# A change to a kernel

A Trainium2 kernel in raw Bass. Each change is traced through the code before it is run; then its result is given, and at the end why.

## The inputs

From the reference program:

~~~python
kernel_name = 'mk_cond_resid_d1_seqx_r2_73e926'
_drawn_inputs = setup_inputs
def setup_inputs(seed: int=0):
    np.random.seed(seed)
    _w = jnp.asarray
    def _rec_inputs():
        import jax
        import jax.numpy as jnp
        _rk = jax.random.key(seed)
        x = 0.0001044 + 1 * jax.random.normal(jax.random.fold_in(_rk, 1), (16, 512, 512), jnp.float32)
        _lenS = 512 - jax.random.randint(jax.random.fold_in(_rk, 7), (16,), 0, max(1, 512 // 4) + 1, jnp.int32)
        _lenS2 = 512 - jax.random.randint(jax.random.fold_in(_rk, 8), (16,), 0, max(1, 512 // 4) + 1, jnp.int32)
        cond_1024 = 0.00141218 + 0.997886 * jax.random.normal(jax.random.fold_in(_rk, 11), (16, 512), jnp.float32)
        return (x, cond_1024)
    x, cond_1024 = _rec_inputs()
    def _L0_cond_setup():
        import jax, jax.numpy as jnp
        import numpy as np
        B, T, C = (64, 256, 512)
        key = jax.random.key(seed)
        ks = jax.random.split(key, 17)
        s_in = 1.0 / np.sqrt(C)
        def lin(kw, kb, fan_in):
            s = 1.0 / np.sqrt(fan_in)
            W = jax.random.uniform(kw, (C, fan_in), jnp.float32, -s, s)
            b = jax.random.uniform(kb, (C,), jnp.float32, -s, s)
            return (W, b)
        Wxz, bxz = lin(ks[0], ks[1], C)
        Whz, bhz = lin(ks[2], ks[3], C)
        Wxr, bxr = lin(ks[4], ks[5], C)
        Whr, bhr = lin(ks[6], ks[7], C)
        Wxh, bxh = lin(ks[8], ks[9], C)
        Whh, bhh = lin(ks[10], ks[11], C)
        Whq, bhq = lin(ks[12], ks[13], C)
        X = jax.random.normal(ks[14], (B, T, C), jnp.float32)
        h0 = jax.random.normal(ks[15], (B, C), jnp.float32)
        return {'X': X, 'h0': h0, 'Wxz': Wxz, 'bxz': bxz, 'Whz': Whz, 'bhz': bhz, 'Wxr': Wxr, 'bxr': bxr, 'Whr': Whr, 'bhr': bhr, 'Wxh': Wxh, 'bxh': bxh, 'Whh': Whh, 'bhh': bhh, 'Whq': Whq, 'bhq': bhq}
    _L0_cond_all = _L0_cond_setup()
    _L0_cond_in = {k: v for k, v in _L0_cond_all.items() if k in ('Wxz', 'bxz', 'Whz', 'bhz', 'Wxr', 'bxr', 'Whr', 'bhr', 'Wxh', 'bxh', 'Whh', 'bhh', 'Whq', 'bhq')}
    del _L0_cond_all
    return {'x': x, 'cond_1024': cond_1024, 'L0_cond_Wxz': _L0_cond_in['Wxz'], 'L0_cond_bxz': _L0_cond_in['bxz'], 'L0_cond_Whz': _L0_cond_in['Whz'], 'L0_cond_bhz': _L0_cond_in['bhz'], 'L0_cond_Wxr': _L0_cond_in['Wxr'], 'L0_cond_bxr': _L0_cond_in['bxr'], 'L0_cond_Whr': _L0_cond_in['Whr'], 'L0_cond_bhr': _L0_cond_in['bhr'], 'L0_cond_Wxh': _L0_cond_in['Wxh'], 'L0_cond_bxh': _L0_cond_in['bxh'], 'L0_cond_Whh': _L0_cond_in['Whh'], 'L0_cond_bhh': _L0_cond_in['bhh'], 'L0_cond_Whq': _L0_cond_in['Whq'], 'L0_cond_bhq': _L0_cond_in['bhq']}
def setup_inputs(seed=0):
    import zlib
    import numpy as np
    out = dict(_drawn_inputs(seed))
    spreads = {}
    factors = {'cond_1024': 3.353,
     'L0_cond_bxz': 22.801,
     'L0_cond_Whz': 4.098,
     'L0_cond_bhz': 24.378,
     'L0_cond_Wxr': 8.0,
     'L0_cond_bxr': 200.0,
     'L0_cond_Whr': 8.0,
     'L0_cond_bhr': 200.0,
     'L0_cond_bxh': 4.701,
     'L0_cond_bhh': 4.614}
    for name, (base, spread) in spreads.items():
        noise = np.random.default_rng([zlib.crc32(name.encode()), seed]).standard_normal(out[name].shape)
        drawn = base * np.exp(spread * noise) if base else spread * noise
        out[name] = jnp.asarray(drawn.astype(out[name].dtype))
    for name, factor in factors.items():
        out[name] = (out[name] * factor).astype(out[name].dtype)
    return out
~~~

## The kernel

This version passes the check below. Parts that the changes do not touch are left out, as marked.

~~~python
from contextlib import ExitStack
import concourse.bass as bass
from concourse import mybir
F32 = mybir.dt.float32
ALU = mybir.AluOpType
ACT = mybir.ActivationFunctionType
P = 128
G = 4
Q = 32
B = 16
C = G * P
R, Z, H = range(3)
PARTS = [(0, 1), (1, 2), (2, 4)]
N = len(PARTS)
BLOCK = 96
HALF = 2 * BLOCK
COLS = 2 * HALF
X_OF = {1: 4, 2: 5, 3: 3, 4: 6, 5: 0, 6: 1, 7: 2}
W_OF = {1: 4, 2: 5, 3: 6, 4: 3, 5: 0, 6: 1, 7: 2}
X_RAW = {(0, 0): 0, (0, 1): 1, (1, 1): 2, (1, 0): 3}
W_RAW = {(0, 0): 0, (1, 0): 1, (1, 1): 2, (0, 1): 3}
FIRST, SECOND = (1, 2, 4), (5, 6, 7, 3)
PLACE = {b: n for n, b in enumerate(FIRST + SECOND)}
V0, V1, U1, T1, T2, T3, T4 = 4, 5, 6, 0, 1, 2, 3
def gru(nc, x_t, x_res, h0, w_x, w_h, w_q, b_gate, b_out, out):
    turns = x_t.shape[0]
    pairs = 4 * turns
    half = G // 2
    YW = P // 2
    with ExitStack() as ctx:
        def sb(name, shape):
            return ctx.enter_context(nc.sbuf_tensor(name, shape, F32))
        def bank(name):
            return ctx.enter_context(nc.psum_tensor(name, [P, 512], F32))
        def sem(name):
            return ctx.enter_context(nc.semaphore(name))
# ... lines 37 to 76 left out
        a_bank = bank("a_bank")
        b_bank = bank("b_bank")
        c_bank = bank("c_bank")
        d_bank = bank("d_bank")
# ... lines 81 to 85 left out
        wq_loaded = sem("wq_loaded")
# ... lines 87 to 100 left out
        x_loaded = sem("x_loaded")
        s_ready = {n: sem(f"s{n}_ready") for n in range(1, 5)}
        x_sub_made = sem("x_sub_made")
        p1a_done, p2a_done, p3a_done, p4a_done, p5a_done, p6a_done, p7a_done = (
            sem(f"p{a}a_done") for a in range(1, 8))
        p1d_done, p2d_done, p3d_done, p4d_done, p5d_done, p6d_done, p7d_done = (
            sem(f"p{a}d_done") for a in range(1, 8))
        a_started, d_started = sem("a_started"), sem("d_started")
        b_put_a, c_put_a, b_put_d, c_put_d = (sem(n) for n in ("b_put_a", "c_put_a", "b_put_d", "c_put_d"))
        b_started_a, b_started_d = sem("b_started_a"), sem("b_started_d")
        p5a_out, p5d_out = sem("p5a_out"), sem("p5d_out")
        z11a_out, z12a_out, z21a_out, z22a_out = (sem(n) for n in ("z11a_out", "z12a_out", "z21a_out", "z22a_out"))
        z11d_out, z12d_out, z21d_out, z22d_out = (sem(n) for n in ("z11d_out", "z12d_out", "z21d_out", "z22d_out"))
# ... lines 114 to 117 left out
        u_put = [sem("u_put0"), sem("u_put1")]
        v_put = [sem("v_put0"), sem("v_put1")]
        kept_ready = sem("kept_ready")
        q_filled = sem("q_filled")
        y_filled = sem("y_filled")
        yt_ready = [sem(f"yt{n}_ready") for n in range(1, 5)]
        bias_q_ready = sem("bias_q_ready")
        ys13_ready = sem("ys13_ready")
        ys2_ready = sem("ys2_ready")
        ys4_ready = sem("ys4_ready")
# ... lines 128 to 132 left out
        q16_copied = sem("q16_copied")
        q167_ready = sem("q167_ready")
        yv_a_put = sem("yv_a_put")
        y_u_put = sem("y_u_put")
        yv_b_put = sem("yv_b_put")
        y_loaded = [sem("y_loaded0"), sem("y_loaded1")]
        y_projected = sem("y_projected")
# ... lines 140 to 148 left out
        reset_ready = [sem(f"reset_ready{h}") for h in range(N)]
        state_ready = [sem(f"state_ready{h}") for h in range(N)]
        block = ctx.enter_context(nc.Block())
        Q16_AT, Q5_AT, Q7_AT, Y_AT = 0, YW, 2 * YW, (3 * YW, 3 * YW + P)
        RH = 2 * P
        def flat(t):
            return t.rearrange("p m b -> p (m b)")
        def gate_rows(g, par, rows):
            if g == Z:
                return v_bank[rows, P * par:P * (par + 1)]
            at = 0 if g == R else P
            return u_bank[par][rows, at:at + P]
        def gate_part(g, par, a, b):
            if g == Z:
                return v_bank[:, P * par + Q * a:P * par + Q * b]
            at = 0 if g == R else P
            return u_bank[par][:, at + Q * a:at + Q * b]
        def state_before(c):
            par, s = divmod(c, 2)
            return states[:, 1 - par, :, 2 * B:3 * B] if s == 0 else states[:, par, :, B:2 * B]
        def w_block(slot, j, l):
            return w_all[:, slot].rearrange("p (j t l c) -> p j t l c", j=2, t=G, l=2)[:, j, :, l, :]
        def w_summed(n, slot):
            return w_sub[:, n - 1, slot].rearrange("p (t c) -> p t c", t=G)
        def turn_loop(eng, turn):
            turn(0)
            turn(1)
            with eng.Fori(2, turns - 2) as n:
                turn(n)
            turn(turns - 2, begins=False)
            turn(turns - 1, ends=False, begins=False)
        @block.sync
        def _(sp):
            def load_x(k):
                sp.dma_start(x_all[:, 4:8], x_t[k + 2]).then_inc(x_loaded, 16)
            def load_res(k, par):
                sp.dma_start(y_io[:, par], x_res[k]).then_inc(y_loaded[par], 16)
            def store(k, par):
                sp.wait_ge(y_added, k + 1)
                sp.dma_start(out[k], y_io[:, par]).then_inc(stored[par], 16)
            def turn(n, ends=True, begins=True):
                first = isinstance(n, int) and n == 0
                for odd in range(2):
                    i = 2 * n + odd
                    if odd == 0 and begins and not first:
                        sp.wait_ge(x_sub_made, 4 * n)
                        sp.wait_ge(p4a_done, n)
                        load_x(n)
                    if not first:
                        for par in range(2):
                            sp.wait_ge(stored[par], 16 * (i - 1))
                            load_res(2 * i - 2 + par, par)
                    if not first or odd == 1:
                        for par in range(2):
                            store(2 * i - 2 + par, par)
            sp.dma_start(x_plain[:, 0, 0:2], x_t[0][:, 0:2]).then_inc(x_first_loaded, 16)
            sp.dma_start(w_all[:, 4:6], w_x[:, 0:2]).then_inc(wx_loaded[0], 16)
            sp.dma_start(h0_in[:], h0).then_inc(h0_loaded, 16)
            sp.dma_start(w_all[:, 6:8], w_x[:, 2:4]).then_inc(wx_loaded[1], 16)
            sp.dma_start(x_plain[:, 0, 2:4], x_t[0][:, 2:4]).then_inc(x_second_loaded, 16)
            for g in range(3):
                sp.dma_start(wh[g][:], w_h[g]).then_inc(wh_loaded[g], 16)
            sp.dma_start(x_plain[:, 1], x_t[1]).then_inc(x_rest_loaded, 16)
            load_x(0)
            sp.wait_ge(wh_loaded[Z], 16)
            sp.dma_start(wq[:], w_q).then_inc(wq_loaded, 16)
            sp.dma_start(bias_out[:], b_out).then_inc(bias_out_loaded, 16)
            load_res(0, 0)
            load_res(1, 1)
            turn_loop(sp, turn)
            for par in range(2):
                sp.wait_ge(stored[par], 16 * (2 * turns - 1))
                load_res(pairs - 2 + par, par)
            for par in range(2):
                store(pairs - 2 + par, par)
            for par in range(2):
                sp.wait_ge(stored[par], 32 * turns)
        @block.gpsimd
        def _(pool):
            def output_biases():
                pool.wait_ge(bias_out_loaded, 16)
                nc.gpsimd.tensor_copy(bias_q[:, 0:YW], bias_out[:, 0:YW])
                nc.gpsimd.tensor_tensor(bias_q[:, YW:2 * YW], bias_out[:, YW:P], bias_out[:, 0:YW], ALU.subtract)
                nc.gpsimd.memset(bias_q[:, 2 * YW:3 * YW], 0.0).then_inc(bias_q_ready, 1)
# ... lines 233 to 264 left out
            def combine(op, made, z, x, k):
                pool.wait_ge(made, 7 * k + op - 1) if op > 1 or not isinstance(k, int) or k > 0 else None
                of = {1: (x(0, 0), z(1), z(2)), 2: (z(6), z(1), z(6)), 3: (z(3), z(5), z(3)),
                      4: (x(0, 1), z(6), z(3)), 5: (z(7), z(6), z(7)), 6: (x(1, 0), z(7), z(4)),
                      7: (x(1, 1), z(7), z(5))}[op]
                nc.gpsimd.tensor_tensor(*of, ALU.add).then_inc(made, 1)
            def part(i, l, row=None, cols=None):
                at = HALF * cols + BLOCK * l
                if row is None:
                    return x_parts[:].rearrange("p (a i) c -> p a i c", a=2)[:, :, i, at:at + BLOCK]
                return x_parts[:, 2 * row + i, at:at + BLOCK]
            def combine_11(op, k):
                if op == 1:
                    pool.wait_ge(z11a_out, k + 1)
                    wait_put(v_put[0], 2 * (k + 1))
                elif op == 2:
                    pool.wait_ge(z11d_out, k + 1)
                elif op == 6:
                    wait_put(v_put[1], 2 * (k + 1))
                combine(op, made_11, lambda b: z_of[:, 0, PLACE[b]], lambda i, l: part(i, l, 0, 0), k)
            def combine_21(op, k):
                if op == 1:
                    pool.wait_ge(z21a_out, k + 1)
                    wait_put(v_put[0], 2 * (k + 1) + 1)
                elif op == 2:
                    pool.wait_ge(z21d_out, k + 1)
                elif op == 6:
                    wait_put(v_put[1], 2 * (k + 1) + 1)
                combine(op, made_21, lambda b: z_of[:, 2, PLACE[b]], lambda i, l: part(i, l, 1, 0), k)
# ... lines 294 to 305 left out
            def wait_put(put, count):
                pool.wait_ge(put, count)
            def after_state(t):
                pool.wait_ge(state_ready[N - 1], t + 1)
            def after_sums(i):
                pool.wait_ge(ys4_ready, i + 1)
            def after_reset(t):
                pool.wait_ge(reset_ready[N - 1], t + 1)
            def after_kept(t):
                pool.wait_ge(kept_ready, t + 1)
            def w_t3(m):
                at = slice(m * G * BLOCK, (m + 1) * G * BLOCK)
                nc.gpsimd.tensor_tensor(w_all[:, T3, at], w_all[:, U1, at], w_all[:, 7, at], ALU.subtract
                                        ).then_inc(t_ready[T3], 1)
            def w_sub3(slot):
                if slot in t_ready:
                    pool.wait_ge(t_ready[slot], 4 if slot == T3 else 2 if slot == T4 else 1)
                nc.gpsimd.tensor_tensor(w_summed(3, slot), w_block(slot, 1, 1), w_block(slot, 0, 1), ALU.subtract
                                        ).then_inc(w_sub3_made, 1)
# ... lines 325 to 444 left out
        def _(pe):
            def x_products(to, a, blocks, only=None):
                x, w = X_OF[a], W_OF[a]
                x_raw = x_all[:, x].rearrange("p (i j q) -> p i j q", i=2, j=2)
                for at, b in enumerate(blocks):
                    if only is not None and at not in only:
                        continue
                    of = {1: x_raw[:, 0, 0], 2: x_raw[:, 0, 1], 4: x_raw[:, 1, 1], 3: x_sub[:, 3, x],
                          5: x_sub[:, 0, x], 6: x_sub[:, 1, x], 7: x_sub[:, 2, x]}[b]
                    by = {1: lambda: w_block(w, 0, 0), 2: lambda: w_block(w, 1, 0), 3: lambda: w_block(w, 1, 1),
                          4: lambda: w_summed(4, w), 5: lambda: w_summed(1, w), 6: lambda: w_summed(2, w),
                          7: lambda: w_summed(3, w)}[b]()
                    for j in range(G):
                        mm = nc.tensor.matmul(to[Q * j:Q * (j + 1), BLOCK * at:BLOCK * (at + 1)], of, by[:, j, :],
                                              start=False, stop=True, skip_group_check=True)
                return mm
# ... lines 461 to 475 left out
            def plain_to_gates(q):
                par = q % 2
                plain(q, lambda rows, lo, hi: u_bank[par][rows, lo:hi], 0, RH)
                plain(q, lambda rows, lo, hi: v_bank[rows, P * par + lo - RH:P * par + hi - RH], RH, P)
            def plain_to(q, to):
                plain(q, lambda rows, lo, hi: to[rows, lo:hi], 0, COLS).then_inc(plain_done, 1)
            def y_product(at, of, w):
                for m in range(half):
                    for j in range(G):
                        mm = nc.tensor.matmul(y_bank[Q * j:Q * (j + 1), at:at + YW], of(m), w(m, j), start=False,
                                              stop=(m == half - 1), skip_group_check=True)
                return mm
            def state(par, part):
                return lambda m: states[:, par, part * half + m, B:3 * B]
            def state_sum(n):
                return lambda m: h_sum[n][:, m, :]
            def wq_part(part, col):
                return lambda m, j: wq[:, part * half + m, P * j + col:P * j + col + YW]
            def wq_of(n):
                return lambda m, j: wq_sum[n - 1][:, m, YW * j:YW * (j + 1)]
            def q1():
                y_product(Q16_AT, state(0, 0), wq_part(0, 0)).then_inc(q1_done, 1)
            def q2():
                y_product(Y_AT[0], state(0, 1), wq_part(1, 0)).then_inc(q2_done, 1)
            def q3():
                y_product(Y_AT[0] + YW, state_sum(4), wq_part(1, YW)).then_inc(q34_done, 1)
            def q4():
                y_product(Y_AT[1], state(1, 1), wq_of(4))
            def q5():
                y_product(Q5_AT, state_sum(1), wq_of(1)).then_inc(q57_done, 1)
            def q6():
                y_product(Q16_AT, state_sum(2), wq_of(2)).then_inc(q6_done, 1)
            def q7():
                y_product(Q7_AT, state_sum(3), wq_of(3))
            def project_y(par):
                to, at = ((a_bank, 0), (y_bank, Y_AT[1]))[par]
                for m in range(G):
                    for h, (a, _) in enumerate(PARTS):
                        if m == a:
                            pe.wait_ge(state_ready[h], 2 * pairs - 1 + 2 * par)
                    for j in range(G):
                        mm = nc.tensor.matmul(to[Q * j:Q * (j + 1), at:at + P],
                                              states[:, par, m, B:3 * B], wq[:, m, P * j:P * (j + 1)], start=False,
                                              stop=(m == G - 1), skip_group_check=True)
                return mm
            def recur(g, t, c):
                par, s = divmod(c, 2)
                if isinstance(t, int) and t == 0:
                    pe.wait_ge(wh_loaded[g], 16)
                for m in range(G):
                    for h, (a, _) in enumerate(PARTS):
                        if m == a and g == R:
                            pe.wait_ge(state_ready[h], t + 1)
                        if m == a and g == H:
                            pe.wait_ge(reset_ready[h], t + 1)
                    if g == H:
                        of = reset_state[:, m, B:2 * B] if s == 0 else reset_state[:, m, :]
                    else:
                        of = state_before(c)[:, m] if s == 0 else states[:, par, m, 0:2 * B]
                    rows = B if s == 0 else 2 * B
                    for j in range(G):
                        mm = nc.tensor.matmul(gate_rows(g, par, slice(Q * j, Q * j + rows)), of,
                                              wh[g][:, m, P * j:P * (j + 1)], start=False,
                                              stop=(m == G - 1), skip_group_check=True)
                mm.then_inc(pre_done[g], 1)
            def half_turn(i, t, x_gap, first=False, end=False):
                for c in range(4):
                    par, s = divmod(c, 2)
                    if s == 0 and not (first and par == 0):
                        if first:
                            pass
                        else:
                            pe.wait_ge(u_put[par], i)
                    recur(R, t + c, c)
                    if first and c == 0:
                        plain_to(2, a_bank)
                    if s == 0 and not first:
                        pe.wait_ge(v_put[par], i)
                    recur(Z, t + c, c)
                    if first and c == 0:
                        plain_to(3, b_bank)
                    if c == 0:
                        pe.wait_ge(ys2_ready, i + 1)
                        q6()
                    elif c == 1:
                        pe.wait_ge(q16_copied, i + 1)
                        q7()
                    elif c == 2:
                        if end:
                            pe.wait_ge(yv_b_put, i)
                        else:
                            pe.wait_ge(q_filled, i + 1)
                        q4()
                    elif not end:
                        pe.wait_ge(yv_a_put, i + 1)
                        q2()
                    recur(H, t + c, c)
                    x_gap(c)
                    if c == 1:
                        pe.wait_ge(yt_ready[0], 2)
                        q5()
                    elif c == 2:
                        pe.wait_ge(ys4_ready, i + 1)
                        pe.wait_ge(wq_loaded, 16)
                        q3()
                        if not end:
                            q1()
                    elif c == 3 and end:
                        pe.wait_ge(y_filled, 2)
                        project_y(0).then_inc(y_projected, 1)
            def plain_gap(c):
                if c == 0:
                    pe.wait_ge(x_rest_loaded, 16)
                elif c >= 2:
                    pe.wait_ge(bank_ready, c - 1)
                plain_to(4 + c, (c_bank, d_bank, a_bank, b_bank)[c])
            def batch_begins(c, n):
                if c == 0:
                    pe.wait_ge(a_started, n + 1)
                    pe.wait_ge(x_loaded, 16 * (n + 1))
                    pe.wait_ge(w_sub_made, 3)
                    x_products(a_bank, 1, FIRST).then_inc(p1a_done, 1)
                elif c == 1:
                    pe.wait_ge(b_put_a, n + 1)
                    pe.wait_ge(s_ready[2], n + 1)
                    pe.wait_ge(w_sub_made, 9)
                    x_products(a_bank, 6, FIRST).then_inc(p6a_done, 1)
                    x_products(b_bank, 2, FIRST).then_inc(p2a_done, 1)
                elif c == 2:
                    pe.wait_ge(c_put_a, n + 1)
                    pe.wait_ge(s_ready[3], n + 1)
                    pe.wait_ge(s_ready[4], n + 1)
                    pe.wait_ge(w_sub_made, 15)
                    x_products(a_bank, 7, FIRST).then_inc(p7a_done, 1)
                    x_products(c_bank, 3, FIRST, (0, 1))
                else:
                    x_products(c_bank, 3, FIRST, (2,)).then_inc(p3a_done, 1)
                    pe.wait_ge(b_started_a, n + 1)
                    pe.wait_ge(w_sub_made, 18)
                    x_products(b_bank, 5, FIRST).then_inc(p5a_done, 1)
                    pe.wait_ge(d_started, n + 1)
                    pe.wait_ge(x_sub_made, 4 * n + 4)
                    pe.wait_ge(w_sub3_made, 1)
                    x_products(d_bank, 1, SECOND).then_inc(p1d_done, 1)
            def batch_goes_on(c, n):
                if c == 0:
                    pe.wait_ge(z22a_out, n + 1)
                    x_products(a_bank, 4, FIRST).then_inc(p4a_done, 1)
                    pe.wait_ge(b_put_d, n + 1)
                    pe.wait_ge(w_sub3_made, 5)
                    x_products(d_bank, 6, SECOND).then_inc(p6d_done, 1)
                elif c == 1:
                    x_products(b_bank, 2, SECOND).then_inc(p2d_done, 1)
                    pe.wait_ge(c_put_d, n + 1)
                    x_products(d_bank, 7, SECOND, (0,))
                elif c == 2:
                    x_products(d_bank, 7, SECOND, (1, 2, 3)).then_inc(p7d_done, 1)
                    x_products(c_bank, 3, SECOND, (0,))
                else:
                    x_products(c_bank, 3, SECOND, (1, 2, 3)).then_inc(p3d_done, 1)
                    pe.wait_ge(b_started_d, n + 1)
                    pe.wait_ge(w_sub3_made, 6)
                    x_products(b_bank, 5, SECOND).then_inc(p5d_done, 1)
            def batch_ends(n):
                pe.wait_ge(z22d_out, n)
                pe.wait_ge(w_sub3_made, 7)
                x_products(d_bank, 4, SECOND).then_inc(p4d_done, 1)
            def batch_gap(c, n, later):
                with pe.If(later):
                    with pe.If_lt(pe.to_reg(n), turns - 2):
                        batch_goes_on(c, n)
                with pe.Else():
                    if c == 0:
                        with pe.If(n):
                            batch_ends(n)
                    with pe.If_lt(pe.to_reg(n), turns - 2):
                        batch_begins(c, n)
            pe.wait_ge(zeros_ready, 1)
            for j in range(G):
                nc.tensor.matmul(y_bank[Q * j:Q * (j + 1), :], zeros[:, 0:Q], zeros[:], start=True, stop=True)
            pe.wait_ge(ones_ready, 1)
            pe.wait_ge(bias_loaded, 16)
            for to, at, cols in ((b_bank, 0, COLS), (u_bank[0], 0, RH), (v_bank, RH, RH), (u_bank[1], 0, RH),
# ... lines 659 to 666 left out
            pe.wait_ge(wx_loaded[1], 16)
            plain_to_gates(0)
            plain_to_gates(1)
            pe.wait_ge(x_second_loaded, 16)
            pe.wait_ge(bias_ready, 1)
            pe.wait_ge(sums_zeroed, 2)
            half_turn(0, 0, plain_gap, first=True)
            with pe.Fori(0, turns - 1) as n:
                with pe.Fori(0, 2) as later:
                    half_turn(2 * n + 1 + later, 8 * n + 4 + 4 * later, lambda c: batch_gap(c, n, later))
            half_turn(2 * turns - 1, 8 * turns - 4, lambda c: None, end=True)
            project_y(1).then_inc(y_projected, 1)
        @block.scalar
        def _(act):
            def fill_q():
                nc.scalar.copy(y_bank[:, 0:3 * YW], bias_q[:]).then_inc(q_filled, 1)
            def copy_q1(i):
                act.wait_ge(q1_done, i + 1)
                nc.scalar.copy(y_bank[:, Y_AT[0]:Y_AT[0] + YW], y_bank[:, Q16_AT:Q16_AT + YW]).then_inc(yv_a_put, 1)
            def put_u(par, values):
                nc.scalar.copy(u_bank[par][:, 0:RH], values[:, 0:RH]).then_inc(u_put[par], 1)
            def put_v(par, values):
                nc.scalar.copy(v_bank[:, P * par:P * (par + 1)], values[:, RH:COLS]).then_inc(v_put[par], 1)
            def x_part(p, n):
                row, i = divmod(p, 2)
                if isinstance(n, int) and n < 2:
                    act.wait_ge(plain_out, 4 * n + p - 1)
                    return x_first[:, 4 * n + p - 2]
                act.wait_ge(made_x2, 7 * (n - 2) + (7 if i else 4))
                act.wait_ge(made_21 if row else made_11, 7 * (n - 2) + (7 if i else 4))
                return x_parts[:, p]
            def keep_plain(q):
                act.wait_ge(plain_done, q - 1)
                of = (c_bank, d_bank, a_bank, b_bank)[q % 4]
                nc.scalar.copy(x_first[:, q - 2], of[:, 0:COLS]).then_inc(plain_out, 1)
            n_first, n_second = 3 * BLOCK, 4 * BLOCK
            def start_a(k):
                if not isinstance(k, int) or k > 0:
                    act.wait_ge(z21a_out, k)
                nc.scalar.copy(a_bank[:, 0:n_first], start_of[:, 0, 0:n_first]).then_inc(a_started, 1)
            def start_d(k):
                if not isinstance(k, int) or k > 0:
                    act.wait_ge(z21d_out, k)
                nc.scalar.copy(d_bank[:, 0:n_second], start_of[:, 1]).then_inc(d_started, 1)
            def start_b_a(k):
                act.wait_ge(z11a_out, k + 1)
                nc.scalar.copy(b_bank[:, 0:n_first], start_of[:, 2, 0:n_first]).then_inc(b_started_a, 1)
            def start_b_d(k):
                act.wait_ge(z11d_out, k + 1)
                nc.scalar.copy(b_bank[:, 0:n_second], start_of[:, 3]).then_inc(b_started_d, 1)
            def a_to_b(k):
                act.wait_ge(p1a_done, k + 1)
                if not isinstance(k, int) or k > 0:
                    act.wait_ge(p5d_out, k)
                nc.scalar.copy(b_bank[:, 0:n_first], a_bank[:, 0:n_first]).then_inc(b_put_a, 1)
            def a_to_c(k):
                act.wait_ge(p6a_done, k + 1)
                if not isinstance(k, int) or k > 0:
                    act.wait_ge(z12d_out, k)
                nc.scalar.copy(c_bank[:, 0:n_first], a_bank[:, 0:n_first]).then_inc(c_put_a, 1)
            def d_to_b(k):
                act.wait_ge(p1d_done, k + 1)
                act.wait_ge(p5a_out, k + 1)
                nc.scalar.copy(b_bank[:, 0:n_second], d_bank[:, 0:n_second]).then_inc(b_put_d, 1)
            def d_to_c(k):
                act.wait_ge(p6d_done, k + 1)
                act.wait_ge(z12a_out, k + 1)
                nc.scalar.copy(c_bank[:, 0:n_second], d_bank[:, 0:n_second]).then_inc(c_put_d, 1)
            def z_place(z, blocks):
                at = 0 if blocks == n_first else 3
                return z_of[:, z, at:at + blocks // BLOCK].rearrange("p b c -> p (b c)")
            def z11_first(k):
                act.wait_ge(p2a_done, k + 1)
                if not isinstance(k, int) or k > 0:
                    act.wait_ge(made_11, 7 * k)
                nc.scalar.copy(z_place(0, n_first), b_bank[:, 0:n_first]).then_inc(z11a_out, 1)
            def z11_second(k):
                act.wait_ge(p2d_done, k + 1)
                nc.scalar.copy(z_place(0, n_second), b_bank[:, 0:n_second]).then_inc(z11d_out, 1)
            def z21_first(k):
                act.wait_ge(p4a_done, k + 1)
                if not isinstance(k, int) or k > 0:
                    act.wait_ge(made_21, 7 * k)
                nc.scalar.copy(z_place(2, n_first), a_bank[:, 0:n_first]).then_inc(z21a_out, 1)
            def z21_second(k):
                act.wait_ge(p4d_done, k + 1)
                nc.scalar.copy(z_place(2, n_second), d_bank[:, 0:n_second]).then_inc(z21d_out, 1)
            def p5_out_first(k):
                act.wait_ge(p5a_done, k + 1)
                if not isinstance(k, int) or k > 0:
                    act.wait_ge(z22a_out, k)
                    act.wait_ge(z12a_out, k)
                nc.scalar.copy(p5_first[:], b_bank[:, 0:n_first]).then_inc(p5a_out, 1)
            def p5_out_second(k):
                act.wait_ge(p5d_done, k + 1)
                if not isinstance(k, int) or k > 0:
                    act.wait_ge(z22d_out, k)
                    act.wait_ge(z12d_out, k)
                nc.scalar.copy(p5_second[:], b_bank[:, 0:n_second]).then_inc(p5d_out, 1)
            def turn(n, ends=True, begins=True):
                static = isinstance(n, int)
                first = static and n == 0
                last = not ends
                ends = ends and not first
                for s8 in range(8):
# ... lines 772 to 802 left out
                    if c == 2:
# ... lines 804 to 806 left out
                        else:
                            act.wait_ge(y_u_put, i)
                            nc.scalar.copy(y_bank[:, Y_AT[1]:Y_AT[1] + YW], q167[:]).then_inc(yv_b_put, 1)
                        if not end:
                            fill_q()
                    elif c == 3:
# ... lines 813 to 816 left out
                        else:
                            nc.scalar.copy(a_bank[:, 0:P], bias_out[:]).then_inc(y_filled, 1)
                            nc.scalar.copy(y_bank[:, Y_AT[1]:Y_AT[1] + P], bias_out[:]).then_inc(y_filled, 1)
                    for h, (a, b) in enumerate(PARTS):
                        act.wait_ge(r_turned[h], t + 1)
# ... lines 822 to 841 left out
                    if c == 0:
                        act.wait_ge(q6_done, i + 1)
                        nc.scalar.copy(q16[:], y_bank[:, Q16_AT:Q16_AT + YW]).then_inc(q16_copied, 1)
                    for h, (a, b) in enumerate(PARTS):
                        act.wait_ge(h_turned[h], t + 1)
# ... lines 847 to 849 left out
            act.wait_ge(biases_in, 1)
            nc.scalar.copy(bias_rows[:], b_bank[:, 0:COLS]).then_inc(bias_ready, 1)
            turn_loop(act, turn)
        @block.vector
        def _(dve):
            def turn_pre(g, par, part, done):
                a, b = part
                nc.vector.transpose(flat(pre_t[g][:, a:b]), gate_part(g, par, a, b)).then_inc(done, 1)
            def add_y(par, loads, y):
                dve.wait_ge(y_loaded[par], 16 * loads)
                nc.vector.tensor_tensor(y_io[:, par, :], y, y_io[:, par, :], ALU.add).then_inc(y_added, 1)
            def outputs(par):
                return y_bank[:, Y_AT[par]:Y_AT[par] + P]
            def state_sums(i):
                h_a0, h_a1, h_b0, h_b1 = (states[:, par, part * half:(part + 1) * half, B:3 * B]
                                          for par in range(2) for part in range(2))
                for h in range(N):
                    dve.wait_ge(state_ready[h], 4 * i + 1)
                nc.vector.tensor_tensor(h_sum[1][:], h_b0, h_b1, ALU.add)
                nc.vector.tensor_tensor(h_sum[3][:], h_a0, h_b0, ALU.subtract).then_inc(ys13_ready, 1)
                dve.wait_ge(ys13_ready, i)
                nc.vector.tensor_tensor(h_sum[2][:], h_sum[1][:], h_a0, ALU.subtract).then_inc(ys2_ready, 1)
                dve.wait_ge(ys2_ready, i + 1)
                nc.vector.tensor_tensor(h_sum[4][:], h_a1, h_sum[2][:], ALU.subtract).then_inc(ys4_ready, 1)
            def put_y(i):
                q5, q7 = (y_bank[:, at:at + YW] for at in (Q5_AT, Q7_AT))
                dve.wait_ge(q16_copied, i + 1)
                dve.wait_ge(q57_done, i + 1)
                nc.vector.tensor_tensor(q167[:], q16[:], q7, ALU.add).then_inc(q167_ready, 1)
                nc.vector.tensor_tensor(y_bank[:, Y_AT[0] + YW:Y_AT[0] + P], q16[:], q5, ALU.add)
                dve.wait_ge(q167_ready, i)
                nc.vector.tensor_tensor(y_bank[:, Y_AT[1] + YW:Y_AT[1] + P], q167[:], q5, ALU.add).then_inc(y_u_put, 1)
            def output_weight_sum(n, m):
                v, u = (wq[:].rearrange("p m (j c) -> p m j c", j=G)[:, :, :, c:c + YW] for c in (0, YW))
                t = [w.rearrange("p m (j c) -> p m j c", j=G) for w in wq_sum]
                of = ((u[:, m], v[:, m]), (u[:, half + m], t[0][:, m]), (u[:, half + m], u[:, m]),
                      (v[:, half + m], t[1][:, m]))[n]
                if n % 2 == 1:
                    dve.wait_ge(yt_ready[n // 2], m + 1)
                nc.vector.tensor_tensor(t[n][:, m], *of, ALU.subtract).then_inc(yt_ready[n], 1)
            made = []
            def sub_sum(slot, *which):
# ... lines 892 to 894 left out
                for m in which:
                    if m == 1 and slot in t_ready:
                        dve.wait_ge(t_ready[slot], 4 if slot == T3 else 2 if slot == T4 else 1)
                    elif m > 1:
                        dve.wait_ge(w_sub_made, len(made))
                    made.append(slot)
                    nc.vector.tensor_tensor(t[m], *of[m], ALU.subtract).then_inc(w_sub_made, 1)
            def w_t4(h):
                at = slice(h * G * HALF, (h + 1) * G * HALF)
                dve.wait_ge(t_ready[T2], 1)
                nc.vector.tensor_tensor(w_all[:, T4, at], w_all[:, V1, at], w_all[:, T2, at], ALU.subtract
                                        ).then_inc(t_ready[T4], 1)
            def z_place(z, lo, hi):
                return z_of[:, z, lo:hi].rearrange("p b c -> p (b c)")
            n_first, n_second = 3 * BLOCK, 4 * BLOCK
            def read_x2(k):
                if not isinstance(k, int) or k > 0:
                    dve.wait_ge(made_x2, 7 * k)
            def z22_first(k):
                dve.wait_ge(p7a_done, k + 1)
                dve.wait_ge(p5a_out, k + 1)
                read_x2(k)
                nc.vector.tensor_tensor(z_place(3, 0, 3), a_bank[:, 0:n_first], p5_first[:], ALU.add
                                        ).then_inc(z22a_out, 1)
            def z12_first(k):
                dve.wait_ge(p3a_done, k + 1)
                dve.wait_ge(p5a_out, k + 1)
                read_x2(k)
                nc.vector.tensor_tensor(z_place(1, 0, 3), c_bank[:, 0:n_first], p5_first[:], ALU.add
                                        ).then_inc(z12a_out, 1)
            def z22_second(k):
                dve.wait_ge(p7d_done, k + 1)
                dve.wait_ge(p5d_out, k + 1)
                nc.vector.tensor_tensor(z_place(3, 3, 7), d_bank[:, 0:n_second], p5_second[:], ALU.add
                                        ).then_inc(z22d_out, 1)
            def z12_second(k):
                dve.wait_ge(p3d_done, k + 1)
                dve.wait_ge(p5d_out, k + 1)
                nc.vector.tensor_tensor(z_place(1, 3, 7), c_bank[:, 0:n_second], p5_second[:], ALU.add
                                        ).then_inc(z12d_out, 1)
# ... lines 935 to 1035 left out
_W = "L0_cond_"
def kernel(**inputs):
# ... lines 1038 to 1042 left out
    batch, steps, chans = x.shape
    pairs = steps // 2
    def by_block(v):
        return v.reshape(*v.shape[:-1], G, Q, G).swapaxes(-1, -2).reshape(v.shape)
    def weight(name, blocked):
        w = _np.asarray(inputs[_W + name]).T.reshape(P, G, C)
        return by_block(w) if blocked else w
    def bias(name):
        return _np.asarray(inputs[_W + name])
    def in_rows(v):
        return _np.repeat(v.reshape(G, -1), Q, axis=0)
    def in_rhz(r, h, z):
        return _np.concatenate([v.reshape(*v.shape[:-1], G, P) for v in (r, h, z)], axis=-1)
# ... lines 1056 to 1072 left out
    for name, v in data.items():
        v = _np.ascontiguousarray(v)
        arrays[f"in_{name}"] = v
        a[name] = nc.dram_tensor(f"in_{name}", v.shape, _mybir.dt.from_np(v.dtype), kind="ExternalInput").ap()
    out = nc.dram_tensor("out", (pairs, P, P), _mybir.dt.float32, kind="ExternalOutput").ap()
# ... lines 1078 to 1083 left out
~~~

## The check

Each version is built for the chip and then run in the instruction-level simulator with its race detector on. The run must end, and the outputs must be finite and agree with the reference within bounds. A version can fail by a data race, a semaphore race, a deadlock, NaN or inf, wrong values, a read of memory that it has not written, or a refusal by the build. The simulator fills memory that was never written with NaN and refuses most reads of bytes that still belong to an earlier tile.

## Change 1, to the kernel above

~~~diff
--- before.py
+++ after.py
@@ -4,6 +4,7 @@
 F32 = mybir.dt.float32
 ALU = mybir.AluOpType
 ACT = mybir.ActivationFunctionType
+PE = mybir.EngineType.PE
 P = 128
 G = 4
 Q = 32
@@ -518,16 +519,18 @@
                                               states[:, par, m, B:3 * B], wq[:, m, P * j:P * (j + 1)], start=False,
                                               stop=(m == G - 1), skip_group_check=True)
                 return mm
-            def recur(g, t, c):
+            def recur(g, ready, c, put=None, first=False):
                 par, s = divmod(c, 2)
-                if isinstance(t, int) and t == 0:
+                if first:
                     pe.wait_ge(wh_loaded[g], 16)
                 for m in range(G):
                     for h, (a, _) in enumerate(PARTS):
                         if m == a and g == R:
-                            pe.wait_ge(state_ready[h], t + 1)
+                            pe.wait_ge(state_ready[h], ready)
                         if m == a and g == H:
-                            pe.wait_ge(reset_ready[h], t + 1)
+                            pe.wait_ge(reset_ready[h], ready)
+                    if m == G - 1 and put is not None:
+                        pe.wait_ge(v_put[par], put)
                     if g == H:
                         of = reset_state[:, m, B:2 * B] if s == 0 else reset_state[:, m, :]
                     else:
@@ -538,118 +541,131 @@
                                               wh[g][:, m, P * j:P * (j + 1)], start=False,
                                               stop=(m == G - 1), skip_group_check=True)
                 mm.then_inc(pre_done[g], 1)
-            def half_turn(i, t, x_gap, first=False, end=False):
+            def outputs_between(c, i, end=False, first=False):
+                if c == 0:
+                    pe.wait_ge(ys2_ready, i + 1)
+                    q6()
+                elif c == 1:
+                    pe.wait_ge(q16_copied, i + 1)
+                    q7()
+                elif c == 2:
+                    if end:
+                        pe.wait_ge(yv_b_put, i)
+                    else:
+                        pe.wait_ge(q_filled, i + 1)
+                    q4()
+                elif not end:
+                    pe.wait_ge(yv_a_put, i + 1)
+                    q2()
+            def outputs_gap(c, i, end=False, first=False):
+                if c == 1:
+                    if first:
+                        pe.wait_ge(yt_ready[0], 2)
+                    else:
+                        pe.wait_ge(u_put[1], i)
+                    q5()
+                elif c == 2:
+                    pe.wait_ge(ys4_ready, i + 1)
+                    if first:
+                        pe.wait_ge(wq_loaded, 16)
+                    q3()
+                    if not end:
+                        q1()
+                elif c == 3 and end:
+                    pe.wait_ge(y_filled, 2)
+                    project_y(0).then_inc(y_projected, 1)
+            def steps(at, x_gap, within=None, end=False, first=False):
                 for c in range(4):
-                    par, s = divmod(c, 2)
-                    if s == 0 and not (first and par == 0):
-                        if first:
-                            pass
-                        else:
-                            pe.wait_ge(u_put[par], i)
-                    recur(R, t + c, c)
+                    if c > 0:
+                        recur(R, t + c + 1, c, i if c == 2 and not first else None)
+                        if within is not None and c > 1:
+                            within(c)
                     if first and c == 0:
                         plain_to(2, a_bank)
-                    if s == 0 and not first:
-                        pe.wait_ge(v_put[par], i)
-                    recur(Z, t + c, c)
+                    recur(Z, None, c, first=first and c == 0)
                     if first and c == 0:
                         plain_to(3, b_bank)
                     if c == 0:
-                        pe.wait_ge(ys2_ready, i + 1)
-                        q6()
-                    elif c == 1:
-                        pe.wait_ge(q16_copied, i + 1)
-                        q7()
-                    elif c == 2:
-                        if end:
-                            pe.wait_ge(yv_b_put, i)
-                        else:
-                            pe.wait_ge(q_filled, i + 1)
-                        q4()
-                    elif not end:
-                        pe.wait_ge(yv_a_put, i + 1)
-                        q2()
-                    recur(H, t + c, c)
+                        i, t = at()
+                        if within is not None:
+                            outputs_between(c, i)
+                            within(1)
+                            recur(H, t + 1, c)
+                            x_gap(c)
+                            continue
+                    outputs_between(c, i, end, first)
+                    recur(H, t + c + 1, c, first=first and c == 0)
+                    if c == 3 and not end:
+                        pe.wait_ge(u_put[0], i + 1)
                     x_gap(c)
-                    if c == 1:
-                        pe.wait_ge(yt_ready[0], 2)
-                        q5()
-                    elif c == 2:
-                        pe.wait_ge(ys4_ready, i + 1)
-                        pe.wait_ge(wq_loaded, 16)
-                        q3()
-                        if not end:
-                            q1()
-                    elif c == 3 and end:
-                        pe.wait_ge(y_filled, 2)
-                        project_y(0).then_inc(y_projected, 1)
+                    outputs_gap(c, i, end, first)
+                if not end:
+                    recur(R, t + 5, 0, i + 1)
             def plain_gap(c):
                 if c == 0:
                     pe.wait_ge(x_rest_loaded, 16)
                 elif c >= 2:
                     pe.wait_ge(bank_ready, c - 1)
                 plain_to(4 + c, (c_bank, d_bank, a_bank, b_bank)[c])
-            def batch_begins(c, n):
+            def batch_begins(c, k):
                 if c == 0:
-                    pe.wait_ge(a_started, n + 1)
-                    pe.wait_ge(x_loaded, 16 * (n + 1))
+                    pe.wait_ge(a_started, k)
+                    x_products(a_bank, 1, FIRST, (0, 1))
                     pe.wait_ge(w_sub_made, 3)
-                    x_products(a_bank, 1, FIRST).then_inc(p1a_done, 1)
+                    x_products(a_bank, 1, FIRST, (2,)).then_inc(p1a_done, 1)
                 elif c == 1:
-                    pe.wait_ge(b_put_a, n + 1)
-                    pe.wait_ge(s_ready[2], n + 1)
+                    pe.wait_ge(b_put_a, k)
+                    x_products(a_bank, 6, FIRST, (0, 1))
                     pe.wait_ge(w_sub_made, 9)
-                    x_products(a_bank, 6, FIRST).then_inc(p6a_done, 1)
+                    x_products(a_bank, 6, FIRST, (2,)).then_inc(p6a_done, 1)
                     x_products(b_bank, 2, FIRST).then_inc(p2a_done, 1)
                 elif c == 2:
-                    pe.wait_ge(c_put_a, n + 1)
-                    pe.wait_ge(s_ready[3], n + 1)
-                    pe.wait_ge(s_ready[4], n + 1)
+                    pe.wait_ge(c_put_a, k)
+                    x_products(a_bank, 7, FIRST, (0, 1))
                     pe.wait_ge(w_sub_made, 15)
-                    x_products(a_bank, 7, FIRST).then_inc(p7a_done, 1)
+                    x_products(a_bank, 7, FIRST, (2,)).then_inc(p7a_done, 1)
                     x_products(c_bank, 3, FIRST, (0, 1))
                 else:
                     x_products(c_bank, 3, FIRST, (2,)).then_inc(p3a_done, 1)
-                    pe.wait_ge(b_started_a, n + 1)
+                    pe.wait_ge(b_started_a, k)
+                    x_products(b_bank, 5, FIRST, (0,))
+                    pe.wait_ge(d_started, k)
+                    x_products(b_bank, 5, FIRST, (1,))
                     pe.wait_ge(w_sub_made, 18)
-                    x_products(b_bank, 5, FIRST).then_inc(p5a_done, 1)
-                    pe.wait_ge(d_started, n + 1)
-                    pe.wait_ge(x_sub_made, 4 * n + 4)
+                    x_products(b_bank, 5, FIRST, (2,)).then_inc(p5a_done, 1)
+                    pe.wait_ge(x_sub_made, 4 * k)
+                    x_products(d_bank, 1, SECOND, (0, 1))
                     pe.wait_ge(w_sub3_made, 1)
-                    x_products(d_bank, 1, SECOND).then_inc(p1d_done, 1)
-            def batch_goes_on(c, n):
+                    x_products(d_bank, 1, SECOND, (2, 3)).then_inc(p1d_done, 1)
+            def batch_goes_on(c, k):
                 if c == 0:
-                    pe.wait_ge(z22a_out, n + 1)
+                    pe.wait_ge(z22a_out, k)
                     x_products(a_bank, 4, FIRST).then_inc(p4a_done, 1)
-                    pe.wait_ge(b_put_d, n + 1)
+                    pe.wait_ge(b_put_d, k)
+                    x_products(d_bank, 6, SECOND, (0, 1))
                     pe.wait_ge(w_sub3_made, 5)
-                    x_products(d_bank, 6, SECOND).then_inc(p6d_done, 1)
+                    x_products(d_bank, 6, SECOND, (2, 3)).then_inc(p6d_done, 1)
                 elif c == 1:
                     x_products(b_bank, 2, SECOND).then_inc(p2d_done, 1)
-                    pe.wait_ge(c_put_d, n + 1)
+                    pe.wait_ge(c_put_d, k)
                     x_products(d_bank, 7, SECOND, (0,))
                 elif c == 2:
                     x_products(d_bank, 7, SECOND, (1, 2, 3)).then_inc(p7d_done, 1)
                     x_products(c_bank, 3, SECOND, (0,))
                 else:
                     x_products(c_bank, 3, SECOND, (1, 2, 3)).then_inc(p3d_done, 1)
-                    pe.wait_ge(b_started_d, n + 1)
+                    pe.wait_ge(b_started_d, k)
+                    x_products(b_bank, 5, SECOND, (0, 1))
                     pe.wait_ge(w_sub3_made, 6)
-                    x_products(b_bank, 5, SECOND).then_inc(p5d_done, 1)
-            def batch_ends(n):
-                pe.wait_ge(z22d_out, n)
+                    x_products(b_bank, 5, SECOND, (2, 3)).then_inc(p5d_done, 1)
+            def batch_ends(k):
+                pe.wait_ge(z22d_out, k)
+                x_products(d_bank, 4, SECOND, (0, 1))
                 pe.wait_ge(w_sub3_made, 7)
-                x_products(d_bank, 4, SECOND).then_inc(p4d_done, 1)
-            def batch_gap(c, n, later):
-                with pe.If(later):
-                    with pe.If_lt(pe.to_reg(n), turns - 2):
-                        batch_goes_on(c, n)
-                with pe.Else():
-                    if c == 0:
-                        with pe.If(n):
-                            batch_ends(n)
-                    with pe.If_lt(pe.to_reg(n), turns - 2):
-                        batch_begins(c, n)
+                x_products(d_bank, 4, SECOND, (2, 3)).then_inc(p4d_done, 1)
+            def last_gap(c):
+                if c == 0:
+                    batch_ends(turns - 2)
             pe.wait_ge(zeros_ready, 1)
             for j in range(G):
                 nc.tensor.matmul(y_bank[Q * j:Q * (j + 1), :], zeros[:, 0:Q], zeros[:], start=True, stop=True)
@@ -670,11 +686,45 @@
             pe.wait_ge(x_second_loaded, 16)
             pe.wait_ge(bias_ready, 1)
             pe.wait_ge(sums_zeroed, 2)
-            half_turn(0, 0, plain_gap, first=True)
-            with pe.Fori(0, turns - 1) as n:
-                with pe.Fori(0, 2) as later:
-                    half_turn(2 * n + 1 + later, 8 * n + 4 + 4 * later, lambda c: batch_gap(c, n, later))
-            half_turn(2 * turns - 1, 8 * turns - 4, lambda c: None, end=True)
+            recur(R, 1, 0, first=True)
+            steps(lambda: (0, 0), plain_gap, first=True)
+            steps_done, halves, batch, begins = (pe.alloc_register(n) for n in ("steps_done", "halves", "batch", "begins"))
+            for register, value in ((steps_done, 4), (halves, 1), (batch, 1), (begins, 1)):
+                pe.reg_mov(register, value)
+            pe.addr_align(256, offset=0, max_nops=0)
+            pe.br("four_steps")
+            with nc.body("four_steps", valid_engines=[PE]):
+                def now():
+                    return (pe.snap(halves, min_val=1, max_val=2 * turns),
+                            pe.snap(steps_done, min_val=4, max_val=8 * turns))
+                def within(c):
+                    if c == 1:
+                        batch_now.append(pe.snap(batch, min_val=1, max_val=turns))
+                    elif c == 2:
+                        pe.reg_add(halves, halves, 1)
+                    elif c == 3:
+                        pe.reg_add(steps_done, steps_done, 4)
+                def batch_gap(c):
+                    k = batch_now[0]
+                    with pe.If_ne(begins, 0):
+                        if c == 0:
+                            with pe.If_ne(batch, 1):
+                                batch_ends(k - 1)
+                        batch_begins(c, k)
+                        if c == 3:
+                            pe.reg_mov(begins, 0)
+                    with pe.Else():
+                        batch_goes_on(c, k)
+                        if c == 3:
+                            pe.reg_mov(begins, 1)
+                            pe.reg_add(batch, batch, 1)
+                here, batch_now = [], []
+                steps(now, batch_gap, within)
+                back = pe.br_lt(steps_done, 8 * turns - 12, on_true="four_steps", on_false="last_steps")
+            nc.switch_bb("last_steps")
+            steps(lambda: (2 * turns - 3, 8 * turns - 12), last_gap)
+            steps(lambda: (2 * turns - 2, 8 * turns - 8), lambda c: None)
+            steps(lambda: (2 * turns - 1, 8 * turns - 4), lambda c: None, end=True)
             project_y(1).then_inc(y_projected, 1)
         @block.scalar
         def _(act):
@@ -701,6 +751,7 @@
                 nc.scalar.copy(x_first[:, q - 2], of[:, 0:COLS]).then_inc(plain_out, 1)
             n_first, n_second = 3 * BLOCK, 4 * BLOCK
             def start_a(k):
+                act.wait_ge(x_loaded, 16 * (k + 1))
                 if not isinstance(k, int) or k > 0:
                     act.wait_ge(z21a_out, k)
                 nc.scalar.copy(a_bank[:, 0:n_first], start_of[:, 0, 0:n_first]).then_inc(a_started, 1)
@@ -716,11 +767,14 @@
                 nc.scalar.copy(b_bank[:, 0:n_second], start_of[:, 3]).then_inc(b_started_d, 1)
             def a_to_b(k):
                 act.wait_ge(p1a_done, k + 1)
+                act.wait_ge(s_ready[2], k + 1)
                 if not isinstance(k, int) or k > 0:
                     act.wait_ge(p5d_out, k)
                 nc.scalar.copy(b_bank[:, 0:n_first], a_bank[:, 0:n_first]).then_inc(b_put_a, 1)
             def a_to_c(k):
                 act.wait_ge(p6a_done, k + 1)
+                act.wait_ge(s_ready[3], k + 1)
+                act.wait_ge(s_ready[4], k + 1)
                 if not isinstance(k, int) or k > 0:
                     act.wait_ge(z12d_out, k)
                 nc.scalar.copy(c_bank[:, 0:n_first], a_bank[:, 0:n_first]).then_inc(c_put_a, 1)
~~~

### Trace

1. The diff, in order.
 - `PE` engine name added.
 - `recur` takes `ready`, an optional `put` (a `v_put[par]` wait before the last `m`) and `first`.
 - `half_turn` becomes `outputs_between`, `outputs_gap` and `steps`. R of step 0 moves to the tail of the preceding `steps`. `u_put[0]` and `u_put[1]` waits move.
 - `batch_begins` and `batch_goes_on` take `k` = old `n + 1`. Products are split around the `w_sub_made`, `w_sub3_made` and `d_started` waits.
 - PE waits on `x_loaded` and `s_ready[2..4]` disappear, and ACT gains them in `start_a`, `a_to_b`, `a_to_c`.
 - Two nested `Fori` become a hand-made branch loop with registers `steps_done`, `halves`, `batch`, `begins`, followed by three unrolled `steps`.

2. Is any half missed or repeated? Let T = `turns`. The unrolled first `steps` has i=0, t=0. Registers start at `halves`=1, `steps_done`=4. Trip 1: `now()` gives (1, 4), `within(2)` makes `halves` 2 and `within(3)` makes `steps_done` 8. Trip m has i=m, t=4m. The branch repeats while `steps_done < 8T - 12`, so the last trip has t=8T-16, i=2T-4. The tail runs i=2T-3, 2T-2, 2T-1 with t=8T-12, 8T-8, 8T-4. The old loop gave i=1..2T-2 and then 2T-1. All halves appear once.

3. Do the increments in mid body spoil `i` and `t`? Both come from `pe.snap` after Z of step 0, before `reg_add`. R at c=2 uses t+3, H at c=3 uses t+4, and the tail R uses `t + 5` and `i + 1` from the snapped values. For trip 1 that is state count 9; the next half has t=8 and once needed t+1=9. `recur(Z, None, 0)` precedes `now()`, but Z never reads `ready`. Closed.

4. Batch parity. Trip 1: `begins`=1, `batch`=1, k=1; `batch_ends` is skipped, and `begins` is cleared only at c=3. Trip 2: the else arm with k=1, then `begins`=1, `batch`=2. Trip 3: `batch_ends(1)`, then `batch_begins(.., 2)`. There are 2(T-2) trips, so k reaches T-2. `last_gap` runs `batch_ends(turns - 2)` at i=2T-3, as old n=T-2 did. Clearing `begins` inside the taken arm cannot enter the else arm, because the branch is already decided. `batch_now` is filled before `batch_gap(0)`.

5. Weight and state waits. First R, Z and H each pass `first=True`, so all three `wh_loaded` waits survive. `yt_ready[0]` ≥ 2 and `wq_loaded` ≥ 16 are now taken only in half 0. Those values never fall and PE is one stream, so later halves inherit them.

6. Gate bank refills. Old half i≥1 required `u_put[0]` ≥ i before R(0), `v_put[0]` ≥ i before Z(0), `u_put[1]` ≥ i before R(2) and `v_put[1]` ≥ i before Z(2). Now the preceding half waits `u_put[0]` ≥ i+1 at c=3, the tail R waits `v_put[0]` ≥ i+1, `outputs_gap(1)` waits `u_put[1]` ≥ i, and R(2) waits `v_put[1]` ≥ i. Half 0 skips par 1, as before. Half 2T-2 waits 2T-1 for the end half. No accumulation runs before its refill.

7. Can these earlier waits form a cycle? `u_put[0]` ≥ i+1 now precedes the c=3 gap. In half 0 that gap is `plain_to(7, b_bank)`. The refill is for pair 2 and needs `plain_out` ≥ 1, met from `plain_to(2)` at c=0. Later, half 2n+3 awaits the refill from batch n, whose row 0 needs z12 and z22; `p3d_done` came at c=3 of half 2n+2. So the data are available. The remaining question is whether ACT issues something needing the c=3 gap before the refill. ACT's `turn` is partly left out, so its order is not visible.

8. `v_put` now gates completion of R. A cycle would close if ACT refilled v only after `r_turned` of that same step. The par 0 columns of `v_bank` are last used at c=1 of the preceding half, with two steps between. The placement itself is in left-out lines; nothing printed shows a cycle.

9. `d_started` is awaited after one block of product 5. `start_d(k)` waits `z21d_out`, raised by ACT's own earlier copy, and nothing from product 5 of this batch. ACT placing `p5_out_first` ahead of `start_d` would lock. Again the placement is left out.

10. Removed `x_loaded`: PE reads slot 4 after `a_started` ≥ k. `start_a` waits `x_loaded` ≥ 16(k+1) with its own zero-based k, so 16, 32 and so on, before the copy that raises it. Product 2 reads slot 5 from the same DMA. SP's `load_x(k)` needs `p4a_done` ≥ k and `x_sub_made` ≥ 4k. `z21a_out` ≥ k, already required by `start_a`, implies the first, and PE's c=3 wait on batch k-1 demanded the second. SP's preceding stores need `y_added` for pairs through 4k-3, whose last q products belong to half 2k-1, before p4a of half 2k. No cycle is seen.

11. Removed `s_ready`: `a_to_b` waits `s_ready[2]` before `b_put_a`, and PE reads X slot 1 only after that. `a_to_c` takes 3 and 4 before `c_put_a`, covering X slots 2, 3, 0 and 6. The order is transitive through ACT. The producers (`x_sum`) are left out, so whether an ACT stall could hold them cannot be checked.

12. Split products. Product 1 blocks 1 and 2 read raw W slot 4, and W was loaded earlier; block 4 follows `w_sub_made` ≥ 3. Product 6 blocks 1 and 2 read slot 1 (T2) ahead of `w_sub_made` ≥ 9. Is T2 complete? Those blocks use no `w_summed`, but need T2 itself. PE has no direct `t_ready` wait. By half 1 c=1, PE has passed recurrent steps 0 to 4, each depending on DVE transposes; an early setup write is ordered through them. Product 7 (T3, Pool) and product 5 (T1) raise the same question. The T1 and T2 writes are not printed, and `w_t3` is printed without its call place. For p4a, the base already read T4 with only `z22a_out`, an indirect order of this kind.

13. SECOND splits. In product 1, indices 0 and 1 are blocks 5 and 6, and indices 2 and 3 are blocks 7 and 3. Only block 7 reads `w_summed(3, w)`. The `w_sub3_made` wait sits before index 2 in products 1, 6, 5 and 4. `x_sub_made` precedes all of product 1 SECOND. Done increments stay on the final pieces, one each, so counts hold.

14. Semaphores still rise by one producer each, and matmul destinations and dtypes are unchanged. The branch, snap bounds and alignment call show no contradiction: `halves` peaks at 2T-3 and `steps_done` at 8T-12, inside the bounds.

15. Weighing: loop arithmetic, batch parity and refill counts all close. The riskiest new access is product 6 reading T2 before `w_sub_made` ≥ 9, covered as far as printed by the recurrent chain behind `state_ready` and by `b_put_a`. Next come the earlier `u_put`, `v_put` and `d_started` waits, where a lock depends on unprinted ACT order. No printed line fails, so the forecast is a pass, with deadlock or race as the residue.

Verdict before the run: it passes the check (chance of passing: 73 in 100).

### Result

The version passed the check. It also gave the right result on a Trainium2 chip.

## Why change 1 passed

A near version deadlocked:

~~~text
DeadlockException: Deadlock detected!
simulate(): machine quiescent with 52 timeline(s) still parked — deadlock:
  core 0 I-1356: parked on SemWait { wait: SyncWait { sync_type: semaphore, id: 159, ant_name: Some("z22a_out"), wait_mode: sem_ge_reg, wait_value: None, wait_reg: Some("PE_tmp_1353") }, receive_overhead_ns: 29 }
  core 0 I-277: parked on SemWait { wait: SyncWait { sync_type: semaphore, id: 174, ant_name: Some("kept_ready"), wait_mode: sem_ge_imm, wait_value: Some(10), wait_reg: None }, receive_overhead_ns: 8 }
[cut]
~~~

From that version to this one (the hunks that bear on the fault; 2 others are left out):

~~~diff
--- before.py
+++ after.py
@@ -656,12 +664,4 @@
                 pe.wait_ge(w_sub3_made, 7)
                 x_products(d_bank, 4, SECOND, (2, 3)).then_inc(p4d_done, 1)
-            def batch_gap(c, k, odd):
-                with pe.If(odd):
-                    if c == 0:
-                        with pe.If(k - 1):
-                            batch_ends(k - 1)
-                    batch_begins(c, k)
-                with pe.Else():
-                    batch_goes_on(c, k)
             def last_gap(c):
                 if c == 0:
@@ -688,21 +688,42 @@
             pe.wait_ge(sums_zeroed, 2)
             recur(R, 1, 0, first=True)
-            steps(0, 0, plain_gap, first=True)
-            count = pe.alloc_register("count")
-            pe.reg_mov(count, 4)
+            steps(lambda: (0, 0), plain_gap, first=True)
+            steps_done, halves, batch, begins = (pe.alloc_register(n) for n in ("steps_done", "halves", "batch", "begins"))
+            for register, value in ((steps_done, 4), (halves, 1), (batch, 1), (begins, 1)):
+                pe.reg_mov(register, value)
             pe.addr_align(256, offset=0, max_nops=0)
             pe.br("four_steps")
             with nc.body("four_steps", valid_engines=[PE]):
-                hint = []
-                t = pe.snap(count, min_val=4, max_val=8 * turns - 16)
-                odd, k, i = t // 4 % 2, pe.snap(t // 8 + 1), pe.snap(t // 4)
-                steps(i, t, lambda c: batch_gap(c, k, odd), mid=lambda: hint.append(pe.mark_branch_hint_location()), )
-                pe.reg_add(count, count, 4)
-                back = pe.br_lt(count, 8 * turns - 12, on_true="four_steps", on_false="last_steps")
-                back.branch_hint(hint[0])
+                def now():
+                    return (pe.snap(halves, min_val=1, max_val=2 * turns),
+                            pe.snap(steps_done, min_val=4, max_val=8 * turns))
+                def within(c):
+                    if c == 1:
+                        batch_now.append(pe.snap(batch, min_val=1, max_val=turns))
+                    elif c == 2:
+                        pe.reg_add(halves, halves, 1)
+                    elif c == 3:
+                        pe.reg_add(steps_done, steps_done, 4)
+                def batch_gap(c):
+                    k = batch_now[0]
+                    with pe.If_ne(begins, 0):
+                        if c == 0:
+                            with pe.If_ne(batch, 1):
+                                batch_ends(k - 1)
+                        batch_begins(c, k)
+                        if c == 3:
+                            pe.reg_mov(begins, 0)
+                    with pe.Else():
+                        batch_goes_on(c, k)
+                        if c == 3:
+                            pe.reg_mov(begins, 1)
+                            pe.reg_add(batch, batch, 1)
+                here, batch_now = [], []
+                steps(now, batch_gap, within)
+                back = pe.br_lt(steps_done, 8 * turns - 12, on_true="four_steps", on_false="last_steps")
             nc.switch_bb("last_steps")
-            steps(2 * turns - 3, 8 * turns - 12, last_gap)
-            steps(2 * turns - 2, 8 * turns - 8, lambda c: None)
-            steps(2 * turns - 1, 8 * turns - 4, lambda c: None, end=True)
+            steps(lambda: (2 * turns - 3, 8 * turns - 12), last_gap)
+            steps(lambda: (2 * turns - 2, 8 * turns - 8), lambda c: None)
+            steps(lambda: (2 * turns - 1, 8 * turns - 4), lambda c: None, end=True)
             project_y(1).then_inc(y_projected, 1)
         @block.scalar
~~~

The place that could most easily break is the batch number handed to PE. In the passing kernel batch k begins in half 2k-1 and goes on in half 2k, so both halves must use the same k. The new loop keeps this with the register `batch`: it starts at 1, and `pe.reg_add(batch, batch, 1)` runs only at c=3 of the `batch_goes_on` arm. The flag `begins` picks the arm.

The near version computed `odd, k, i = t // 4 % 2, pe.snap(t // 8 + 1), pe.snap(t // 4)`. At t=4 this gives odd=1, k=1. At t=8 it gives odd=0 and k=2, although only batch 1 has begun. `batch_goes_on(0, 2)` then runs `pe.wait_ge(z22a_out, k)` for 2, while one `z22_first` has run. The second needs `p7a_done` of 2, which PE itself would raise only later.

The message fits. It names `z22a_out` with a register wait value on a PE temporary, and `kept_ready` parked at 10, which is `after_kept(9)`: step 8 is done and step 9 never follows. That the parked value is 2 is likely, since the message prints none. The rule comes from the code: a wait on a count must not exceed what can be raised by work that does not lie behind the wait. The pass is also confirmed on a Trainium2 chip.

The trace in hindsight. The forecast was right. Step 4 decided it: k is 1 in trips 1 and 2 and becomes 2 in trip 3, the numbering the near version lost. Step 12 says the base read T4 "with only `z22a_out`"; that is the only wait placed at product 4, but PE had already passed `w_sub_made` ≥ 18 and `w_sub3_made` ≥ 1 in the begins half of that batch. Step 15 ranked the T2 read above the batch number. Steps 7, 8, 9, 11 and 12 rested partly on left-out ACT order or producers; the result settles that no lock or detected race arises there in this version.

To carry over. When nested loops become one loop with a derived counter, tabulate each derived index for the first three trips against the old loop variables, above all where two successive trips must share a batch number that a semaphore wait uses.
